# A change to a kernel

A Trainium2 kernel in raw Bass. Each change is traced through the code before it is run; then its result is given, and at the end why.

## The inputs

From the reference program:

~~~python
kernel_name = 'mk_adaln_ffn_d2_seqx_r8_d9a4bb'
~~~

The reference program's inputs, by name, type and shape:

~~~text
x: float32 [16, 128, 128]
itok_B_0_8: int32 [16]
itok_B_0_15: int32 [16]
L0_cond_W1: float32 [10, 128, 32]
L0_cond_b1: float32 [10, 32]
L0_cond_W2: float32 [10, 32, 128]
L0_cond_b2: float32 [10, 128]
L0_cond_gamma: float32 [10, 128]
L0_cond_beta: float32 [10, 128]
L0_ffn_wqkv: float32 [2, 128, 1536]
L0_ffn_q_scale: float32 [2, 64]
L0_ffn_k_scale: float32 [2, 64]
L0_ffn_wo: float32 [2, 512, 128]
L0_ffn_ln_g: float32 [2, 128]
L0_ffn_ln_b: float32 [2, 128]
L0_ffn_w1: float32 [2, 128, 682]
L0_ffn_b1: float32 [2, 682]
L0_ffn_w2: float32 [2, 341, 128]
L0_ffn_b2: float32 [2, 128]
L1_cond_weights: float32 [16, 128, 128]
L1_cond_b: float32 [16, 128]
L1_ffn_W_fc: float32 [512, 128]
L1_ffn_ln_w: float32 [512]
L1_ffn_ln_b: float32 [512]
L1_ffn_W_proj: float32 [128, 512]
~~~

## The kernel

This version passes the check below. Parts that the changes do not touch are left out, as marked.

~~~python
from contextlib import ExitStack
import numpy as np
import concourse.bass as bass
from concourse import mybir
F32 = mybir.dt.float32
BF16 = mybir.dt.bfloat16
I32 = mybir.dt.int32
F32R = mybir.dt.float32r
ACT = mybir.ActivationFunctionType
ALU = mybir.AluOpType
AX = mybir.AxisListType
P = 128
SEQS, TOK, DIM = 16, 128, 128
HALF = DIM // 2
HEADS, HD = 8, 64
INNER = HEADS * HD
DEPTH = 2
HID = int(DIM * 4 * 2 / 3)
NCH = 3
CH = -(-HID // NCH)
CHUNKS = [(c * CH, min(CH, HID - c * CH)) for c in range(NCH)]
ADIM = 32
FC = 512
W2_AT, GAMMA_AT, BETA_AT, B1_AT, COND = ADIM, ADIM + DIM, ADIM + DIM + 1, ADIM + DIM + 2, ADIM + DIM + 3
GSEQ = 4
GROUPS = SEQS // GSEQ
GTOK = GSEQ * TOK
SKEW = 130
WINDOW = 64
QK_SCALE = 8.0
LN_EPS = 1e-5
RSQRT_MAGIC = float(0x5F3759DF)
NEWTON = 3
RSQRT_OPS = 1 + 3 * NEWTON
class Chain:
    def __init__(self, eng, sem, base):
        self.eng, self.sem, self.base, self.n = eng, sem, base, 0
    def add(self, instruction):
        instruction.then_inc(self.sem, 1)
        self.n += 1
    def wait(self, upto=None):
        self.eng.wait_ge(self.sem, self.base + (self.n if upto is None else upto))
def rsqrt(vec, chain, x, y, t, between=iter(())):
    def wait():
        upto = chain.n
        next(between, None)
        chain.wait(upto)
    chain.add(vec.tensor_scalar(y.bitcast(I32), x.bitcast(I32), -0.5, RSQRT_MAGIC, ALU.mult, ALU.add))
    for _ in range(NEWTON):
# ... lines 50 to 52 left out
        chain.add(vec.scalar_tensor_tensor(out=t, in0=t, scalar=-0.5, in1=x, op0=ALU.mult, op1=ALU.mult))
        wait()
        chain.add(vec.scalar_tensor_tensor(out=y, in0=t, scalar=1.5, in1=y, op0=ALU.add, op1=ALU.mult))
    chain.wait()
def product(pe, out, left, right):
    (lh, ll), (rh, rl) = left, right
    pe.matmul(out, lh, rh, start=True, stop=False)
    pe.matmul(out, lh, rl, start=False, stop=False)
    return pe.matmul(out, ll, rh, start=False, stop=True)
def at_least(eng, sem, value):
    if not isinstance(value, int) or value > 0:
        eng.wait_ge(sem, value)
class StageSemaphores:
    def __init__(self, nc, ctx):
        self.nc, self.ctx, self.made = nc, ctx, {}
    def __call__(self, name):
        if name not in self.made:
            self.made[name] = self.ctx.enter_context(self.nc.semaphore(name))
        return self.made[name]
    def clear(self, eng):
        for made in self.made.values():
            eng.sem_clear(made)
class Memory:
    def __init__(self, nc, ctx):
        def sb(name, shape, dt=F32):
            return ctx.enter_context(nc.sbuf_tensor(name, shape, dt))
        self.bank = ctx.enter_context(nc.psum_tensor("bank", [P, 8, 512], F32))
# ... lines 80 to 91 left out
        self.mv = sb("mv", [P, SEQS, 2])
        self.ve = sb("ve", [P, SEQS])
        self.rstd = sb("rstd", [P, SEQS])
# ... lines 95 to 97 left out
        self.cwc = sb("cwc", [P, SEQS, DIM + 1])
        self.wqkv = sb("wqkv", [P, DEPTH, 3 * INNER])
        self.wqkv2 = [sb(f"wqkv_{k}", [P, DEPTH, 3 * INNER], F32R) for k in ("hi", "lo")]
        self.wo = sb("wo", [P, DEPTH, INNER // P, DIM])
        self.w1 = sb("w1", [P, DEPTH, 2 * HID])
        self.w1s = [sb(f"w1_{k}", [P, DEPTH, 2 * HID], F32R) for k in ("hi", "lo")]
# ... lines 104 to 111 left out
        self.wfT = sb("wfT", [P, FC], F32R)
# ... lines 113 to 116 left out
def prepare_and_adapt(nc, m, a, upcoming):
    with ExitStack() as ctx:
        sem = lambda name: ctx.enter_context(nc.semaphore(name))
        sb = lambda name, shape: ctx.enter_context(nc.sbuf_tensor(name, shape, F32))
# ... lines 121 to 134 left out
        mv = sb("c_mv", [P, SEQS, 2])
        ve = sb("c_ve", [P, SEQS])
        rstd = sb("c_rstd", [P, SEQS])
        tmp = sb("c_tmp", [P, SEQS])
        PX, PH, PA, PN = 0, 2, 4, 6
        block = ctx.enter_context(nc.Block())
        def load_cond(eng, g, j):
            s = GSEQ * g + j
            lang = eng.value_load(m.idx[0:1, 0, s:s + 1], min_val=0, max_val=9)
            eng.dma_start(m.cond[:, s:s + 1, :], a["cond"][bass.ds(lang, 1), :, :].rearrange("o p n -> p o n"))\
                .then_inc(cond_loaded[g][j // 2], 16)
        def to_residual(scale_bias, g):
            for j in range(GSEQ):
                s = GSEQ * g + j
                for k in range(2):
                    rows = slice(k * HALF, (k + 1) * HALF)
                    last = scale_bias(m.res[rows, s, k:k + TOK], m.bank[rows, PN + g % 2, j * P:(j + 1) * P],
                                      m.cond[rows, s, GAMMA_AT:GAMMA_AT + 1], m.cond[rows, s, BETA_AT:BETA_AT + 1])
            return last
        @block.sync
        def _(sp):
            sp.dma_start(m.idx[:, :, :], a["idx"].rearrange("k (o s) -> o k s", o=1)).then_inc(idx_loaded, 16)
            sp.dma_start(m.ident[:, :], a["ident"]).then_inc(const_loaded, 16)
            sp.wait_ge(idx_loaded, 16)
            for g in range(GROUPS):
                for j in range(2):
                    load_cond(sp, g, j)
            sp.dma_start(m.wqkv[:, :, :], a["wqkv"].rearrange("l p n -> p l n")).then_inc(qkv_loaded, 16)
            for dst, name in ((m.mask[:, :], "mask"), (m.rope[:, :, :, :], "rope")):
                sp.dma_start(dst, a[name]).then_inc(table_loaded, 16)
            sp.dma_start(m.qks[:, :, :, :].rearrange("p l t d -> p (l t d)"),
                         a["qks"].partition_broadcast(P)).then_inc(table_loaded, 16)
            sp.dma_start(m.w1[:, :, :], a["w1"].rearrange("l p n -> p l n")).then_inc(w1_loaded, 16)
            for k, name in enumerate(("ln_g0", "ln_b0", "b2")):
                sp.dma_start(m.cols[:, k, :], a[name].rearrange("l p -> p l"),
                             allow_slow_non_contiguous=True).then_inc(w1_loaded, 16)
            for c, (at, n) in enumerate(CHUNKS):
                for half in range(2):
                    sp.dma_start(m.b1[0:n, :, half * NCH + c],
                                 a["b1"][:, half * HID + at:half * HID + at + n].rearrange("l p -> p l"),
                                 allow_slow_non_contiguous=True).then_inc(w1_loaded, 16)
            sp.dma_start(m.wo[:, :, :, :], a["wo"].rearrange("l (c p) n -> p l c n", p=P)).then_inc(rest_loaded, 16)
            for c, (at, n) in enumerate(CHUNKS):
                sp.dma_start(m.w2[0:n, :, c, :], a["w2"][:, at:at + n, :].rearrange("l p n -> p l n"))\
                    .then_inc(rest_loaded, 16)
            for k, name in enumerate(("ln_w", "ln_b")):
                sp.dma_start(m.ln1[:, k, :], a[name].rearrange("(c p) -> p c", p=P),
                             allow_slow_non_contiguous=True).then_inc(rest_loaded, 16)
            sp.wait_ge(rest_loaded, 16 * (3 + NCH))
        @block.gpsimd
        def _(pool):
            pool.memset(m.ones[:, :], 1.0).then_inc(filled, 1)
            pool.wait_ge(idx_loaded, 16)
            for g in range(GROUPS):
                for j in range(2, GSEQ):
                    load_cond(pool, g, j)
                if g == 0:
                    pool.wait_ge(filled, 1)
                    pool.memset(m.res[:, :, :], 0.0).then_inc(filled, 1)
            for layer in range(DEPTH):
                pool.wait_ge(split, layer + 1)
                at_least(pool, split_lo, layer)
                pool.tensor_tensor(m.wqkv2[1][:, layer, :], m.wqkv[:, layer, :],
                                   m.wqkv2[0][:, layer, :].bitcast(F32), ALU.subtract).then_inc(split_lo, 1)
            for layer in range(DEPTH):
                pool.wait_ge(w1_hi, layer + 1)
                pool.wait_ge(split_lo, DEPTH + layer)
                pool.tensor_tensor(m.w1s[1][:, layer, :], m.w1[:, layer, :], m.w1s[0][:, layer, :].bitcast(F32),
                                   ALU.subtract).then_inc(split_lo, 1)
            pool.wait_ge(split_lo, 2 * DEPTH)
            Attention.first_step(upcoming.gpsimd(pool))
        @block.tensor
        def _(pe):
            def turn_x(g):
                pe.wait_ge(x_loaded[g], 16)
                at_least(pe, xt_sb, g - 1)
                for j in range(GSEQ):
                    mm = pe.transpose(m.bank[:, PX + g % 2, j * P:(j + 1) * P], m.x_in[:, GSEQ * g + j, :],
                                      m.ident[:, :])
                mm.then_inc(xt_mm, 1)
            def down_project(g):
                pe.wait_ge(xt_sb, g + 1)
                for loaded in cond_loaded[g]:
                    pe.wait_ge(loaded, 16 * GSEQ // 2)
                at_least(pe, h1_sb, g - 1)
                for j in range(GSEQ):
                    mm = pe.matmul(m.bank[0:ADIM, PH + g % 2, j * P:(j + 1) * P], m.cond[:, GSEQ * g + j, 0:ADIM],
                                   m.xT[:, GSEQ * g + j, :], start=True, stop=True)
                mm.then_inc(h1_mm, 1)
            def up_project(g):
                pe.wait_ge(h1_sb, g + 1)
                at_least(pe, sum_sb, g - 1)
                for j in range(GSEQ):
                    mm = pe.matmul(m.bank[:, PA + g % 2, j * P:(j + 1) * P], h1[:, g % 2, j, :],
                                   m.cond[0:ADIM + 1, GSEQ * g + j, W2_AT:W2_AT + DIM], start=True, stop=True)
                mm.then_inc(ad_mm, 1)
            def turn_back(g):
                pe.wait_ge(xn_sb, g + 1)
                at_least(pe, res_sb, g - 1)
                for j in range(GSEQ):
                    mm = pe.transpose(m.bank[:, PN + g % 2, j * P:(j + 1) * P], xr[:, GSEQ * g + j, :],
                                      m.ident[:, :])
                mm.then_inc(xn_mm, 1)
# ... lines 238 to 241 left out
            pe.wait_ge(sums, 2)
            pe.matmul(m.bank[:, PN, 0:2], m.ones[:, :], m.absum[:, :], start=True, stop=True).then_inc(sum_all, 1)
            down_project(0)
            turn_x(2)
# ... lines 246 to 276 left out
        def _(act):
            for g in range(GROUPS):
                act.dma_start(m.x_in[:, GSEQ * g:GSEQ * (g + 1), :],
                              a["x"][GSEQ * g:GSEQ * (g + 1), :, :].rearrange("s t d -> t s d"))\
                    .then_inc(x_loaded[g], 16)
            act.dma_start(m.wf[:, 0, :].rearrange("p (c n) -> p c n", c=4),
                          a["W_fc"].rearrange("(c p) n -> p c n", p=P)).then_inc(tern_loaded, 16)
            act.dma_start(m.wf[:, 1, :], a["W_proj"]).then_inc(tern_loaded, 16)
            def copy_x(g):
                act.wait_ge(xt_mm, g + 1)
                act.copy(m.xT[:, GSEQ * g:GSEQ * (g + 1), :].rearrange("p s t -> p (s t)"),
                         m.bank[:, PX + g % 2, :]).then_inc(xt_sb, 1)
            def relu(g):
                act.wait_ge(h1_mm, g + 1)
                at_least(act, ad_mm, g - 1)
                for j in range(GSEQ):
                    last = act.activation(h1[0:ADIM, g % 2, j, :], m.bank[0:ADIM, PH + g % 2, j * P:(j + 1) * P],
                                          ACT.Relu, bias=m.cond[0:ADIM, GSEQ * g + j, B1_AT:B1_AT + 1])
                last.then_inc(h1_sb, 1)
            def residual_of(g):
                act.wait_ge(xn_mm, g + 1)
                to_residual(lambda dst, src, gamma, beta: act.activation(dst, src, ACT.Identity, scale=gamma,
                                                                         bias=beta), g).then_inc(res_sb, 1)
            copy_x(0)
            copy_x(1)
            relu(0)
            copy_x(2)
            relu(1)
            copy_x(3)
            relu(2)
            relu(3)
            act.wait_ge(qkv_loaded, 16)
            for layer in range(DEPTH):
                act.copy(m.wqkv2[0][:, layer, :], m.wqkv[:, layer, :]).then_inc(split, 1)
            act.wait_ge(turned, 1)
            act.copy(m.wfT[:, :], m.bank[:, PX, :])
            act.copy(m.wpT[:, :, :].rearrange("p c n -> p (c n)"), m.bank[:, PX + 1, :])
            act.wait_ge(filled, 2)
            residual_of(0)
            act.wait_ge(res_sb, 1)
            upcoming.split_hi(act)
            act.wait_ge(res_sb, 2)
            residual_of(2)
            for layer in range(DEPTH):
                act.wait_ge(scaled, layer + 1)
                act.copy(m.w1s[0][:, layer, :], m.w1[:, layer, :]).then_inc(w1_hi, 1)
            Attention.first_step(upcoming.scalar(act))
        @block.vector
        def _(dve):
# ... lines 326 to 342 left out
            for k in range(2):
                last = vec.scalar_tensor_tensor(out=m.wf[:, k, :], in0=m.wf[:, k, :], scalar=m.thr[:, k:k + 1],
                                                in1=m.wneg[:, k, :], op0=ALU.is_gt, op1=ALU.subtract)
            last.then_inc(ternary, 1)
            norm_chain = Chain(dve, stat_steps, 0)
            def add_adapter(g):
                dve.wait_ge(ad_mm, g + 1)
                s = slice(GSEQ * g, GSEQ * (g + 1))
                vec.tensor_tensor(xr[:, s, :].rearrange("p s t -> p (s t)"), m.bank[:, PA + g % 2, :],
                                  m.x_in[:, s, :].rearrange("p s t -> p (s t)"), ALU.add).then_inc(sum_sb, 1)
                dve.wait_ge(sum_sb, g + 1)
                row_stats(vec, norm_chain, xr[:, s, :], stats[:, s, :])
            def normalise(g):
                s = slice(GSEQ * g, GSEQ * (g + 2))
                inverse_deviation(vec, norm_chain, stats[:, s, :], mv[:, s, :], ve[:, s], rstd[:, s], tmp[:, s],
                                  DIM)
                for h in (g, g + 1):
                    for t in range(GSEQ * h, GSEQ * (h + 1)):
                        last = vec.tensor_scalar(xr[:, t, :], xr[:, t, :], mv[:, t, 0:1], rstd[:, t:t + 1],
                                                 ALU.subtract, ALU.mult)
                    last.then_inc(xn_sb, 1)
            def residual_of(g):
                dve.wait_ge(xn_mm, g + 1)
                dve.wait_ge(res_sb, g)
                to_residual(lambda dst, src, gamma, beta: vec.tensor_scalar(dst, src, gamma, beta,
                                                                            ALU.mult, ALU.add), g)\
                    .then_inc(res_sb, 1)
# ... lines 370 to 379 left out
            for layer in range(DEPTH):
                for k in range(2):
                    vec.tensor_tensor(m.tab[:, layer, k, :, :], m.rope[:, k, :, :], m.qks[:, layer, :, :],
                                      ALU.mult).then_inc(tables, 1)
            upcoming.split_lo(dve)
            residual_of(1)
            dve.wait_ge(b1_mm, 1)
            for layer in range(DEPTH):
                vec.tensor_scalar(m.w1[:, layer, :], m.w1[:, layer, :], m.cols[:, 0, layer:layer + 1],
                                  None, ALU.mult).then_inc(scaled, 1)
                for k in range(2 * NCH):
                    n = CHUNKS[k % NCH][1]
# ... lines 392 to 397 left out
def row_stats(vec, chain, rows, stats):
    for j in range(rows.shape[1]):
        chain.add(vec.bn_stats(stats[:, j, :], rows[:, j, :]))
def inverse_deviation(vec, chain, stats, mv, ve, rstd, tmp, width, between=iter(())):
    chain.wait()
    (me, qe), (mo, qo) = ((stats[:, :, 3 * k + 1], stats[:, :, 3 * k + 2]) for k in range(2))
    mean = mv[:, :, 0]
    chain.add(vec.tensor_tensor(mean, me, mo, ALU.add))
    chain.add(vec.tensor_tensor(tmp, me, mo, ALU.subtract))
    chain.add(vec.tensor_tensor(ve, qe, qo, ALU.add))
    upto = chain.n
    next(between, None)
    chain.wait(upto)
    chain.add(vec.tensor_scalar(mean, mean, 0.5, None, ALU.mult))
    chain.add(vec.scalar_tensor_tensor(out=tmp, in0=tmp, scalar=0.25, in1=tmp, op0=ALU.mult, op1=ALU.mult))
    chain.add(vec.tensor_scalar(ve, ve, 1.0 / width, LN_EPS, ALU.mult, ALU.add))
    upto = chain.n
    next(between, None)
    chain.wait(upto)
    chain.add(vec.tensor_tensor(ve, ve, tmp, ALU.add))
    upto = chain.n
    next(between, None)
    chain.wait(upto)
    rsqrt(vec, chain, ve, rstd, tmp, between)
def group_rows(m, bank):
    return m.bank[:, bank, :].rearrange("p (s d) -> p s d", s=GSEQ)
def turn_rows(pe, m, g, bank):
    for j in range(GSEQ):
        mm = pe.transpose(m.bank[:, bank, j * P:(j + 1) * P], m.res[:, GSEQ * g + j, 0:TOK], m.ident[:, :])
    return mm
def pair_deviation(vec, chain, m, g, between=iter(())):
    s = slice(GSEQ * g, GSEQ * (g + 2))
    inverse_deviation(vec, chain, m.stats[:, s, :], m.mv[:, s, :], m.ve[:, s], m.rstd[:, s], m.tmp[:, s], DIM,
                      between)
def normalise_rows(vec, m, g, bank):
    for j in range(GSEQ):
        s = GSEQ * g + j
        last = vec.tensor_scalar(m.hn[:, s, :], group_rows(m, bank)[:, j, :], m.mv[:, s, 0:1], m.rstd[:, s:s + 1],
                                 ALU.subtract, ALU.mult)
    return last
class AttentionBuffers:
    def __init__(self, nc, ctx):
        def sb(name, shape, dt=F32):
            return ctx.enter_context(nc.sbuf_tensor(name, shape, dt))
        self.hf, self.hv = ([sb(f"{name}_{k}", [P, TOK], F32R) for k in ("hi", "lo")] for name in ("hf", "hv"))
        self.v = sb("v", [P, INNER])
        self.sq, self.ta, self.tb, self.rot = (sb(name, [P, 2 * HEADS, HD]) for name in ("sq", "ta", "tb", "rot"))
        self.ssq, self.ny, self.nt, self.inv = (sb(name, [P, 2 * HEADS]) for name in ("ssq", "ny", "nt", "inv"))
        self.qkT = sb("qkT", [P, 2, 4, TOK])
        self.oT = sb("oT", [P, 4, TOK])
        self.scale, self.mx, self.shift = (sb(name, [P, 2, 4]) for name in ("scale", "mx", "shift"))
        self.prob, self.pT = (sb(name, [P, HEADS, TOK]) for name in ("prob", "pT"))
        self.total, self.tinv = (sb(name, [P, HEADS]) for name in ("total", "tinv"))
class Attention:
    def __init__(self, nc, ctx, m, buf, layer):
        sem = lambda name: ctx.enter_context(nc.semaphore(f"{name}{layer}"))
# ... lines 454 to 465 left out
        scale, mx, shift, prob, pT, total, tinv = (buf.scale, buf.mx, buf.shift, buf.prob, buf.pT, buf.total,
                                                   buf.tinv)
        QK, PV, PS, PT, PO = 0, 2, 3, 5, 7
        norm_n = 2 + 3 * NEWTON
        norm_step = [sem(f"norm_step{k}_") for k in range(norm_n)]
        def residual(s):
            return m.res[:, bass.ds(s, 1), 0:TOK].rearrange("p o t -> p (o t)")
        def split_hi(act):
            act.copy(hf[0][:, :], m.res[:, 0, 0:TOK]).then_inc(front_hi, 1)
        def split_lo(dve):
            dve.wait_ge(front_hi, 1)
            nc.vector.tensor_tensor(hf[1][:, :], m.res[:, 0, 0:TOK], hf[0][:, :].bitcast(F32), ALU.subtract)\
                .then_inc(front_staged, 1)
# ... lines 479 to 543 left out
        def scalar(act):
            def exps(heads):
                for h in heads:
                    last = act.activation(prob[:, h, :], m.bank[:, PS + h // 4, (h % 4) * P:(h % 4 + 1) * P],
                                          ACT.Exp, bias=shift[:, h // 4, h % 4:h % 4 + 1],
                                          scale=scale[:, h // 4, h % 4:h % 4 + 1], accum_out=total[:, h:h + 1])
                return last
            def leading(s, part, last_use, made):
                at_least(act, last_use, s)
                act.copy(part[:, :], residual(s)).then_inc(made, 1)
            def step(i, front, middle, current, back):
                if back:
                    at_least(act, out_mm, i - 1)
                    for half in range(2):
                        act.wait_ge(probT_mm, 2 * i - 1 + half)
                        act.copy(pT[:, 4 * half:4 * half + 4, :].rearrange("p h t -> p (h t)"),
                                 m.bank[:, PT + half, :]).then_inc(probT_sb, 1)
                if current:
                    act.wait_ge(shift_ready, i + 1)
# ... lines 563 to 585 left out
            return step
        def gpsimd(pool):
            def step(i, front, middle, current, back):
                if middle:
                    pool.wait_ge(norm_ready, i + 2)
                    pool.wait_ge(pool_steps, 2 * i + 4)
                    pool.tensor_tensor(rot[:, HEADS:, :], rot[:, HEADS:, :],
                                       inv[:, HEADS:].unsqueeze(2).broadcast_to([P, HEADS, HD]), ALU.mult).then_inc(rotated, 1)
                if current:
                    for half in range(2):
# ... lines 596 to 607 left out
        def vector(dve):
            vec = nc.vector
            def remainder(s, parts, hi_made, made):
                dve.wait_ge(hi_made, s + 1)
                vec.tensor_tensor(parts[1][:, :], residual(s), parts[0][:, :].bitcast(F32), ALU.subtract)\
                    .then_inc(made, 1)
            def rotate(n):
                return vec.tensor_tensor(
                    (ta, tb)[n][:, :, :].rearrange("p (k h) d -> p k h d", k=2),
                    m.bank[:, QK:QK + 2, :].rearrange("p k (h d) -> p k h d", d=HD),
                    m.tab[:, layer, n, :, :].unsqueeze(2).broadcast_to([P, 2, HEADS, HD]), ALU.mult)
            def invert(s, half):
                heads = slice(4 * half, 4 * half + 4)
                dve.wait_ge(prob_sb, 2 * s + 1 + half)
                at_least(dve, prob_ok, 2 * s - 1 + half)
                vec.reciprocal(tinv[:, heads], total[:, heads]).then_inc(inv_ready, 1)
# ... lines 624 to 645 left out
            def add_output(s, k):
                dve.wait_ge(y_mm, s + 1)
                rows = slice(k * HALF, (k + 1) * HALF)
                r = m.res[rows, bass.ds(s, 1), k:k + TOK].rearrange("p o t -> p (o t)")
                return vec.tensor_tensor(r, m.bank[rows, PO, 0:TOK], r, ALU.add)
            def step(i, front, middle, current, back):
# ... lines 652 to 668 left out
                if current:
                    vec.tensor_scalar(scale[:, :, :], inv[:, 0:HEADS].rearrange("p (c r) -> p r c", r=2),
                                      QK_SCALE, None, ALU.mult).then_inc(max_steps, 1)
                if middle:
                    norm(i + 1, 4)
                if current:
                    dve.wait_ge(max_steps, 2 * i + 2)
                    vec.scalar_tensor_tensor(out=shift[:, :, :], in0=mx[:, :, :], scalar=-1.0, in1=scale[:, :, :],
                                             op0=ALU.mult, op1=ALU.mult).then_inc(shift_ready, 1)
                if middle:
                    norm(i + 1, 5)
# ... lines 680 to 722 left out
    def first_step(step):
        step(-2, True, False, False, False)
    @staticmethod
    def later_steps(eng, step):
        for i in range(-1, 2):
            step(i, True, i >= -1, i >= 0, i >= 1)
        with eng.Fori(2, SEQS - 3) as i:
            step(i, True, True, True, True)
        for i in range(SEQS - 3, SEQS + 1):
            step(i, i < SEQS - 2, i < SEQS - 1, i < SEQS, True)
# ... lines 733 to 735 left out
            def _(sp):
                if self.layer > 0:
                    idle_sems.clear(sp)
                else:
                    with sp.Fori(0, SEQS) as s:
                        subject = sp.value_load(m.idx[0:1, 1, bass.ds(s, 1)], min_val=0, max_val=15)
                        sp.dma_start(m.cwc[:, bass.ds(s, 1), :],
                                     a["cwc"][bass.ds(subject, 1), :, :].rearrange("o p n -> p o n"))\
                            .then_inc(self.map_loaded, 16)
                    sp.wait_ge(self.map_loaded, 16 * SEQS)
            @block.tensor
            def _(pe):
                self.later_steps(pe, self.tensor(pe))
            @block.scalar
            def _(act):
                self.later_steps(act, self.scalar(act))
            @block.gpsimd
            def _(pool):
                self.later_steps(pool, self.gpsimd(pool))
            @block.vector
            def _(dve):
                self.later_steps(dve, self.vector(dve))
def add_x(eng, m, g):
    seqs = slice(GSEQ * g, GSEQ * (g + 1))
    for k in range(2):
        rows = slice(k * HALF, (k + 1) * HALF)
        last = eng.tensor_tensor(m.x1T[rows, seqs, :], m.res[rows, seqs, k:k + TOK], m.xT[rows, seqs, :], ALU.add)
    return last
def gated_ffn(nc, m, layer, sem, upcoming):
    with ExitStack() as ctx:
        sb = lambda name, shape, dt=F32: ctx.enter_context(nc.sbuf_tensor(f"{name}{layer}", shape, dt))
        rows_mm, norm_ok, turn_mm, turn_hi, turn_lo, up_mm, gelu_sb, gate_sb = (
            sem(s) for s in ("f_rows_mm", "f_norm_ok", "f_turn_mm", "f_turn_hi", "f_turn_lo",
                             "f_up_mm", "f_gelu_sb", "f_gate_sb"))
        down_mm, res_ok, x1_ok, steps_sem = (sem(s) for s in ("f_down_mm", "f_res_ok", "f_x1_ok", "f_steps"))
        hT = [sb(f"f_hT_{k}", [P, 2, GTOK], F32R) for k in ("hi", "lo")]
        gelu = sb("f_gelu", [CH, 2, GTOK])
        u = sb("f_u", [CH, 2, NCH, GTOK])
        PR, PT, PU, PD = {2: 0, 3: 7}, 1, (2, 4), (6, 7)
        block = ctx.enter_context(nc.Block())
        @block.gpsimd
        def _(pool):
            if upcoming:
                Attention.first_step(upcoming.gpsimd(pool))
            if layer + 1 == DEPTH:
                for g in range(GROUPS - 1):
                    pool.wait_ge(res_ok, g + 1)
                    at_least(pool, x1_ok, g)
                    add_x(pool, m, g).then_inc(x1_ok, 1)
        @block.tensor
        def _(pe):
            def turn(g):
                at_least(pe, norm_ok, g - 1)
                at_least(pe, turn_lo, g)
                for j in range(GSEQ):
                    mm = pe.transpose(m.bank[:, PT, j * P:(j + 1) * P], m.hn[:, GSEQ * g + j, :], m.ident[:, :])
                mm.then_inc(turn_mm, 1)
            def up(g, c):
                n_chunk = NCH * g + c
                pe.wait_ge(turn_lo, g + 1)
                at_least(pe, gate_sb, n_chunk - 1)
                at, n = CHUNKS[c]
                for half in range(2):
                    cols = slice(half * HID + at, half * HID + at + n)
                    mm = product(pe, m.bank[0:n, PU[n_chunk % 2] + half, :],
                                 [w[:, layer, cols] for w in m.w1s], [h[:, g % 2, :] for h in hT])
                mm.then_inc(up_mm, 1)
            def down(g):
                if g == 1:
                    pe.wait_ge(norm_ok, 2)
                at_least(pe, res_ok, g - 1)
                for c, (at, n) in enumerate(CHUNKS):
                    pe.wait_ge(gate_sb, NCH * g + c + 1)
                    mm = pe.matmul(m.bank[:, PD[g % 2], :], m.w2[0:n, layer, c, :], u[0:n, g % 2, c, :],
                                   start=(c == 0), stop=(c == NCH - 1))
                mm.then_inc(down_mm, 1)
            turn(0)
            for g in PR:
                turn_rows(pe, m, g, PR[g]).then_inc(rows_mm, 1)
            for g in range(GROUPS):
                up(g, 0)
                if g > 0:
                    down(g - 1)
                if g + 1 < GROUPS:
                    turn(g + 1)
                elif upcoming:
                    Attention.first_step(upcoming.tensor(pe))
                for c in range(1, NCH):
                    up(g, c)
            down(GROUPS - 1)
        @block.scalar
        def _(act):
            def leading(g):
                act.wait_ge(turn_mm, g + 1)
                at_least(act, up_mm, NCH * (g - 1))
                act.copy(hT[0][:, g % 2, :], m.bank[:, PT, :]).then_inc(turn_hi, 1)
            leading(0)
            for g in range(GROUPS):
                for c, (_, n) in enumerate(CHUNKS):
                    if upcoming and g == GROUPS - 1 and c == 0:
                        act.wait_ge(res_ok, 1)
                        upcoming.split_hi(act)
                    n_chunk = NCH * g + c
                    act.wait_ge(up_mm, n_chunk + 1)
                    at_least(act, gate_sb, n_chunk - 1)
                    act.activation(gelu[0:n, n_chunk % 2, :], m.bank[0:n, PU[n_chunk % 2] + 1, :], ACT.Gelu,
                                   bias=m.b1eff[0:n, layer, NCH + c:NCH + c + 1]).then_inc(gelu_sb, 1)
                    if c == 0 and g + 1 < GROUPS:
                        leading(g + 1)
            if upcoming:
                Attention.first_step(upcoming.scalar(act))
        @block.vector
        def _(dve):
            vec = nc.vector
            def remainder(g):
                dve.wait_ge(turn_hi, g + 1)
                vec.tensor_tensor(hT[1][:, g % 2, :], m.bank[:, PT, :], hT[0][:, g % 2, :].bitcast(F32),
                                  ALU.subtract).then_inc(turn_lo, 1)
            def add_output(g):
                dve.wait_ge(down_mm, g + 1)
                for k in range(2):
                    rows = slice(k * HALF, (k + 1) * HALF)
                    r = m.res[rows, GSEQ * g:GSEQ * (g + 1), k:k + TOK]
                    last = vec.scalar_tensor_tensor(
                        out=r, in0=m.bank[rows, PD[g % 2], :].rearrange("p (s t) -> p s t", s=GSEQ),
                        scalar=m.cols[rows, 2, layer:layer + 1], in1=r, op0=ALU.add, op1=ALU.add)
                last.then_inc(res_ok, 1)
            def gates(g):
                for c, (_, n) in enumerate(CHUNKS):
                    n_chunk = NCH * g + c
                    dve.wait_ge(gelu_sb, n_chunk + 1)
                    at_least(dve, down_mm, g - 1)
                    vec.scalar_tensor_tensor(out=u[0:n, g % 2, c, :], in0=m.bank[0:n, PU[n_chunk % 2], :],
                                             scalar=m.b1eff[0:n, layer, c:c + 1], in1=gelu[0:n, n_chunk % 2, :],
                                             op0=ALU.add, op1=ALU.mult).then_inc(gate_sb, 1)
                    if c == 0 and g + 1 < GROUPS:
                        remainder(g + 1)
                    yield
            chain = Chain(dve, steps_sem, 0)
            remainder(0)
            for g in PR:
                dve.wait_ge(rows_mm, g - 1)
                row_stats(vec, chain, group_rows(m, PR[g]), m.stats[:, GSEQ * g:GSEQ * (g + 1), :])
            first = gates(0)
            next(first)
            pair_deviation(vec, chain, m, 2, first)
            for g in PR:
                normalise_rows(vec, m, g, PR[g]).then_inc(norm_ok, 1)
            for g in range(1, GROUPS - 1):
                for _ in gates(g):
                    pass
                add_output(g - 1)
            if upcoming:
                upcoming.split_lo(dve)
            last = gates(GROUPS - 1)
            next(last)
            add_output(GROUPS - 2)
            for _ in last:
                pass
            if upcoming:
                Attention.first_step(upcoming.vector(dve))
            add_output(GROUPS - 1)
def ternary_mlp(nc, m, a, out):
    with ExitStack() as ctx:
        sem = lambda name: ctx.enter_context(nc.semaphore(name))
        sb = lambda name, shape, dt=F32: ctx.enter_context(nc.sbuf_tensor(name, shape, dt))
        x1_ok, cond_mm, cond_hi, cond_lo, fc_mm, gelu_sb, norm_dve, coef_ready, norm_act = (
            sem(s) for s in ("l_x1_ok", "l_cond_mm", "l_cond_hi", "l_cond_lo", "l_fc_mm",
                             "l_gelu_sb", "l_norm_dve", "l_coef_ready", "l_norm_act"))
        turn_mm, turn_sb, proj_mm, sum_ok, back_mm, back_sb, steps_sem = (
            sem(s) for s in ("l_turn_mm", "l_turn_sb", "l_proj_mm", "l_sum_ok", "l_back_mm", "l_back_sb",
                             "l_steps"))
        stored = [sem(f"l_stored{half}") for half in range(2)]
        cT = [sb(f"l_cT_{k}", [P, 2, GSEQ, TOK], F32R) for k in ("hi", "lo")]
        gl = sb("l_gl", [P, SEQS, FC])
        gT = sb("l_gT", [P, 2, FC // P, GTOK])
        oT = sb("l_oT", [P, 2, GTOK])
        o = sb("l_o", [P, 2, GTOK])
        stats = sb("l_stats", [P, SEQS, 6])
        mv = sb("l_mv", [P, SEQS, 2])
        ve = sb("l_ve", [P, SEQS])
        rstd = sb("l_rstd", [P, SEQS])
        tmp = sb("l_tmp", [P, SEQS])
        offset = sb("l_offset", [P, SEQS])
        last_group = GROUPS - 1
        PC, PF, PT, PP, PB = (0, 7), (1, 2), (3, 4), (5, 0), 6
        block = ctx.enter_context(nc.Block())
        def seqs(g):
            return slice(GSEQ * g, GSEQ * (g + 1))
        @block.sync
        def _(sp):
            for g in range(GROUPS):
                sp.wait_ge(back_sb, g + 1)
                sp.dma_start(out[seqs(g), :, :].rearrange("s t d -> t s d"),
                             o[:, g % 2, :].rearrange("p (s d) -> p s d", s=GSEQ)).then_inc(stored[g % 2], 16)
            for half in stored:
                sp.wait_ge(half, 16 * GROUPS // 2)
        @block.tensor
        def _(pe):
            def up(g):
                if g == last_group:
                    pe.wait_ge(x1_ok, 1)
                at_least(pe, cond_lo, g - 1)
                for j in range(GSEQ):
                    mm = pe.matmul(m.bank[:, PC[g % 2], j * P:(j + 1) * P], m.cwc[:, GSEQ * g + j, 0:DIM],
                                   m.x1T[:, GSEQ * g + j, :], start=True, stop=True)
                mm.then_inc(cond_mm, 1)
            def fc(g):
                pe.wait_ge(cond_lo, g + 1)
                for j in range(GSEQ):
                    at_least(pe, gelu_sb, GSEQ * g + j - 1)
                    pe.matmul(m.bank[:, PF[j % 2], :], cT[0][:, g % 2, j, :], m.wfT[:, :], start=True, stop=False)
                    pe.matmul(m.bank[:, PF[j % 2], :], cT[1][:, g % 2, j, :], m.wfT[:, :], start=False, stop=True)\
                        .then_inc(fc_mm, 1)
            def turn(g, c):
                pe.wait_ge(norm_dve, g + 1)
                at_least(pe, norm_act, g)
                at_least(pe, turn_sb, 4 * g + c - 1)
                for j in range(GSEQ):
                    mm = pe.transpose(m.bank[:, PT[c % 2], j * P:(j + 1) * P],
                                      gl[:, GSEQ * g + j, c * P:(c + 1) * P], m.ident[:, :])
                mm.then_inc(turn_mm, 1)
            def down(g, c):
                if c == 0:
                    at_least(pe, sum_ok, g - 1)
                pe.wait_ge(turn_sb, 4 * g + c + 1)
                mm = pe.matmul(m.bank[:, PP[g % 2], :], m.wpT[:, c, :], gT[:, g % 2, c, :],
                               start=(c == 0), stop=(c == 3))
                if c == 3:
                    mm.then_inc(proj_mm, 1)
            def back(g):
                pe.wait_ge(sum_ok, g + 1)
                at_least(pe, back_sb, g)
                for j in range(GSEQ):
                    mm = pe.transpose(m.bank[:, PB, j * P:(j + 1) * P], oT[:, g % 2, j * P:(j + 1) * P],
                                      m.ident[:, :])
                mm.then_inc(back_mm, 1)
            up(0)
            up(1)
            fc(0)
            up(2)
            fc(1)
            up(3)
            fc(2)
            fc(3)
            for c in range(4):
                turn(0, c)
            for c in range(4):
                down(0, c)
            for c in range(4):
                turn(1, c)
            for g in range(1, GROUPS):
                for c in range(4):
                    if g < last_group:
                        turn(g + 1, c)
                    down(g, c)
                    if c == 0:
                        back(g - 1)
            back(last_group)
        @block.scalar
        def _(act):
            def leading(g):
                act.wait_ge(cond_mm, g + 1)
                at_least(act, fc_mm, GSEQ * (g - 1))
                for j in range(GSEQ):
                    last = act.activation(cT[0][:, g % 2, j, :], m.bank[:, PC[g % 2], j * P:(j + 1) * P],
                                          ACT.Identity, bias=m.cwc[:, GSEQ * g + j, DIM:DIM + 1])
                last.then_inc(cond_hi, 1)
            def gelu(g):
                for j in range(GSEQ):
                    act.wait_ge(fc_mm, GSEQ * g + j + 1)
                    act.activation(gl[:, GSEQ * g + j, :], m.bank[:, PF[j % 2], :], ACT.Gelu).then_inc(gelu_sb, 1)
            def scaled(g, c):
                act.wait_ge(turn_mm, 4 * g + c + 1)
                if c == 0:
                    at_least(act, proj_mm, g - 1)
                act.activation(gT[:, g % 2, c, :], m.bank[:, PT[c % 2], :], ACT.Identity,
                               scale=m.ln1[:, 0, c:c + 1], bias=m.ln1[:, 1, c:c + 1]).then_inc(turn_sb, 1)
            def output(g):
                act.wait_ge(back_mm, g + 1)
                at_least(act, stored[g % 2], 16 * (g // 2))
                act.copy(o[:, g % 2, :], m.bank[:, PB, :]).then_inc(back_sb, 1)
            leading(0)
            leading(1)
            gelu(0)
            leading(2)
            gelu(1)
            leading(3)
            gelu(2)
            gelu(3)
            for g in range(GROUPS):
                for c in range(4):
                    scaled(g, c)
                    if c == 1 and g > 1:
                        output(g - 2)
                if g < last_group:
                    act.wait_ge(coef_ready, g + 1)
                    for s in range(GSEQ * (g + 1) + GSEQ // 2, GSEQ * (g + 2)):
                        last = act.activation(gl[:, s, :], gl[:, s, :], ACT.Identity,
                                              scale=rstd[:, s:s + 1], bias=offset[:, s:s + 1])
                    last.then_inc(norm_act, 1)
            output(last_group - 1)
            output(last_group)
        @block.vector
        def _(dve):
            vec = nc.vector
            chain = Chain(dve, steps_sem, 0)
            def remainder(g):
                dve.wait_ge(cond_hi, g + 1)
                for j in range(GSEQ):
                    last = vec.scalar_tensor_tensor(
                        out=cT[1][:, g % 2, j, :], in0=m.bank[:, PC[g % 2], j * P:(j + 1) * P],
                        scalar=m.cwc[:, GSEQ * g + j, DIM:DIM + 1], in1=cT[0][:, g % 2, j, :].bitcast(F32),
                        op0=ALU.add, op1=ALU.subtract)
                last.then_inc(cond_lo, 1)
            def statistics(g):
                for s in range(GSEQ * g, GSEQ * (g + 1)):
                    dve.wait_ge(gelu_sb, s + 1)
                    row_stats(vec, chain, gl[:, s:s + 1, :], stats[:, s:s + 1, :])
                    yield
            def coefficients(g, between=iter(())):
                s = seqs(g)
                inverse_deviation(vec, chain, stats[:, s, :], mv[:, s, :], ve[:, s], rstd[:, s], tmp[:, s], FC,
                                  between)
                if g > 0:
                    vec.scalar_tensor_tensor(out=offset[:, s], in0=mv[:, s, 0], scalar=-1.0, in1=rstd[:, s],
                                             op0=ALU.mult, op1=ALU.mult).then_inc(coef_ready, 1)
            def normalise(g, count=GSEQ):
                for s in range(GSEQ * g, GSEQ * g + count):
                    last = vec.tensor_scalar(gl[:, s, :], gl[:, s, :], mv[:, s, 0:1], rstd[:, s:s + 1],
                                             ALU.subtract, ALU.mult)
                last.then_inc(norm_dve, 1)
            def add_projection(g):
                dve.wait_ge(proj_mm, g + 1)
                at_least(dve, back_mm, g - 1)
                vec.tensor_tensor(oT[:, g % 2, :], m.bank[:, PP[g % 2], :],
                                  m.x1T[:, seqs(g), :].rearrange("p s t -> p (s t)"), ALU.add).then_inc(sum_ok, 1)
            add_x(vec, m, last_group).then_inc(x1_ok, 1)
            remainder(0)
            remainder(1)
            for _ in statistics(0):
                pass
            remainder(2)
            def statistics_and_remainder():
                yield from statistics(1)
                yield remainder(3)
            coefficients(0, statistics_and_remainder())
            normalise(0)
            coefficients(1, statistics(2))
            normalise(1, GSEQ // 2)
            coefficients(2, statistics(3))
            normalise(2, GSEQ // 2)
            add_projection(0)
            coefficients(3)
            normalise(3, GSEQ // 2)
            for g in range(1, GROUPS):
                add_projection(g)
def program(nc, a, out):
    with ExitStack() as ctx:
        m = Memory(nc, ctx)
        ffn_sems = StageSemaphores(nc, ctx)
        with ExitStack() as layers:
            buf = AttentionBuffers(nc, layers)
            attentions = [Attention(nc, layers, m, buf, layer) for layer in range(DEPTH)]
            prepare_and_adapt(nc, m, a, attentions[0])
            for layer in range(DEPTH):
                attentions[layer].run(nc, m, a, ffn_sems)
                gated_ffn(nc, m, layer, ffn_sems, attentions[layer + 1] if layer + 1 < DEPTH else None)
        ternary_mlp(nc, m, a, out)
def shape_constants():
    i, j = np.arange(TOK)[:, None], np.arange(TOK)[None, :]
    masked = (i < j) | (i > j + WINDOW)
    mask = np.where(masked, -1e30, 0.0).astype(np.float32)
    half = np.arange(0, HD, 2, dtype=np.float32)
    inv_freq = (1.0 / np.float32(10000.0) ** (half / HD)).astype(np.float32)
    t = np.arange(TOK, dtype=np.float32)
    freqs = (t[:, None] * inv_freq[None, :]).astype(np.float32)
    base = ((half + 0.4 * HD) / (1.4 * HD)).astype(np.float32)
    power = ((t - TOK // 2) / float(WINDOW // 2)).astype(np.float32)
    xpos = (base[None, :] ** power[:, None]).astype(np.float32)
    two = lambda z: np.concatenate([z, z], axis=-1)
# ... lines 1117 to 1124 left out
def kernel(**inputs):
# ... lines 1126 to 1129 left out
    cond[:, :, 0:ADIM] = x["L0_cond_W1"]
    cond[:, 0:ADIM, W2_AT:W2_AT + DIM] = x["L0_cond_W2"]
    cond[:, ADIM, W2_AT:W2_AT + DIM] = x["L0_cond_b2"]
    cond[:, :, GAMMA_AT] = x["L0_cond_gamma"]
    cond[:, :, BETA_AT] = x["L0_cond_beta"]
    cond[:, 0:ADIM, B1_AT] = x["L0_cond_b1"]
    arrays = {
        "x": x["x"], "idx": np.stack([x["itok_B_0_8"], x["itok_B_0_15"]]), "cond": cond,
        "cwc": np.concatenate([x["L1_cond_weights"], x["L1_cond_b"][:, :, None]], axis=2),
        "wqkv": x["L0_ffn_wqkv"], "wo": x["L0_ffn_wo"], "w1": x["L0_ffn_w1"], "w2": x["L0_ffn_w2"],
        "b1": x["L0_ffn_b1"], "b2": x["L0_ffn_b2"], "ln_g0": x["L0_ffn_ln_g"], "ln_b0": x["L0_ffn_ln_b"],
# ... lines 1141 to 1143 left out
    arrays |= shape_constants()
    nc = bacc.Bacc("TRN2", target_bir_lowering=False, num_devices=1)
    feed, aps = {}, {}
    for name, value in arrays.items():
        value = np.ascontiguousarray(value)
        feed[f"in_{name}"] = value
        aps[name] = nc.dram_tensor(f"in_{name}", value.shape, mybir.dt.from_np(value.dtype),
                                   kind="ExternalInput").ap()
    out = nc.dram_tensor("out_0", (SEQS, TOK, DIM), F32, kind="ExternalOutput").ap()
# ... lines 1153 to 1155 left out
~~~

## The check

Each version is built for the chip and then run in the instruction-level simulator with its race detector on. The run must end, and the outputs must be finite and agree with the reference within bounds. A version can fail by a data race, a semaphore race, a deadlock, NaN or inf, wrong values, a read of memory that it has not written, or a refusal by the build. The simulator fills memory that was never written with NaN and refuses most reads of bytes that still belong to an earlier tile.

## Change 1, to the kernel above

~~~diff
--- before.py
+++ after.py
@@ -899,26 +899,28 @@
     with ExitStack() as ctx:
         sem = lambda name: ctx.enter_context(nc.semaphore(name))
         sb = lambda name, shape, dt=F32: ctx.enter_context(nc.sbuf_tensor(name, shape, dt))
-        x1_ok, cond_mm, cond_hi, cond_lo, fc_mm, gelu_sb, norm_dve, coef_ready, norm_act = (
+        x1_ok, cond_mm, cond_hi, cond_lo, fc_mm, gelu_sb, norm_dve, norm_pool = (
             sem(s) for s in ("l_x1_ok", "l_cond_mm", "l_cond_hi", "l_cond_lo", "l_fc_mm",
-                             "l_gelu_sb", "l_norm_dve", "l_coef_ready", "l_norm_act"))
+                             "l_gelu_sb", "l_norm_dve", "l_norm_pool"))
         turn_mm, turn_sb, proj_mm, sum_ok, back_mm, back_sb, steps_sem = (
             sem(s) for s in ("l_turn_mm", "l_turn_sb", "l_proj_mm", "l_sum_ok", "l_back_mm", "l_back_sb",
                              "l_steps"))
         stored = [sem(f"l_stored{half}") for half in range(2)]
-        cT = [sb(f"l_cT_{k}", [P, 2, GSEQ, TOK], F32R) for k in ("hi", "lo")]
+        cT = [sb(f"l_cT_{k}", [P, SEQS, TOK], F32R) for k in ("hi", "lo")]
         gl = sb("l_gl", [P, SEQS, FC])
         gT = sb("l_gT", [P, 2, FC // P, GTOK])
         oT = sb("l_oT", [P, 2, GTOK])
-        o = sb("l_o", [P, 2, GTOK])
+        o = gl[:, 0:2, :]
         stats = sb("l_stats", [P, SEQS, 6])
         mv = sb("l_mv", [P, SEQS, 2])
         ve = sb("l_ve", [P, SEQS])
         rstd = sb("l_rstd", [P, SEQS])
         tmp = sb("l_tmp", [P, SEQS])
-        offset = sb("l_offset", [P, SEQS])
         last_group = GROUPS - 1
-        PC, PF, PT, PP, PB = (0, 7), (1, 2), (3, 4), (5, 0), 6
+        POOL_ROWS = GSEQ // 2
+        coefficient_steps = []
+        PC, PF = (0, 7, 3, 4), (1, 2, 5, 6)
+        PT, PP, PB = (3, 4), (5, 0), 6
         block = ctx.enter_context(nc.Block())
         def seqs(g):
             return slice(GSEQ * g, GSEQ * (g + 1))
@@ -935,21 +937,21 @@
             def up(g):
                 if g == last_group:
                     pe.wait_ge(x1_ok, 1)
-                at_least(pe, cond_lo, g - 1)
                 for j in range(GSEQ):
-                    mm = pe.matmul(m.bank[:, PC[g % 2], j * P:(j + 1) * P], m.cwc[:, GSEQ * g + j, 0:DIM],
+                    mm = pe.matmul(m.bank[:, PC[g], j * P:(j + 1) * P], m.cwc[:, GSEQ * g + j, 0:DIM],
                                    m.x1T[:, GSEQ * g + j, :], start=True, stop=True)
                 mm.then_inc(cond_mm, 1)
             def fc(g):
-                pe.wait_ge(cond_lo, g + 1)
-                for j in range(GSEQ):
-                    at_least(pe, gelu_sb, GSEQ * g + j - 1)
-                    pe.matmul(m.bank[:, PF[j % 2], :], cT[0][:, g % 2, j, :], m.wfT[:, :], start=True, stop=False)
-                    pe.matmul(m.bank[:, PF[j % 2], :], cT[1][:, g % 2, j, :], m.wfT[:, :], start=False, stop=True)\
+                for s in range(GSEQ * g, GSEQ * (g + 1)):
+                    pe.wait_ge(cond_lo, s + 1)
+                    at_least(pe, gelu_sb, s + 1 - len(PF))
+                    bank = m.bank[:, PF[s % len(PF)], :]
+                    pe.matmul(bank, cT[0][:, s, :], m.wfT[:, :], start=True, stop=False)
+                    pe.matmul(bank, cT[1][:, s, :], m.wfT[:, :], start=False, stop=True)\
                         .then_inc(fc_mm, 1)
             def turn(g, c):
                 pe.wait_ge(norm_dve, g + 1)
-                at_least(pe, norm_act, g)
+                pe.wait_ge(norm_pool, g + 1)
                 at_least(pe, turn_sb, 4 * g + c - 1)
                 for j in range(GSEQ):
                     mm = pe.transpose(m.bank[:, PT[c % 2], j * P:(j + 1) * P],
@@ -970,16 +972,13 @@
                     mm = pe.transpose(m.bank[:, PB, j * P:(j + 1) * P], oT[:, g % 2, j * P:(j + 1) * P],
                                       m.ident[:, :])
                 mm.then_inc(back_mm, 1)
-            up(0)
-            up(1)
-            fc(0)
-            up(2)
-            fc(1)
-            up(3)
-            fc(2)
-            fc(3)
+            for g in range(GROUPS):
+                up(g)
+            for g in range(GROUPS):
+                fc(g)
             for c in range(4):
                 turn(0, c)
+            pe.wait_ge(gelu_sb, SEQS)
             for c in range(4):
                 down(0, c)
             for c in range(4):
@@ -996,15 +995,14 @@
         def _(act):
             def leading(g):
                 act.wait_ge(cond_mm, g + 1)
-                at_least(act, fc_mm, GSEQ * (g - 1))
                 for j in range(GSEQ):
-                    last = act.activation(cT[0][:, g % 2, j, :], m.bank[:, PC[g % 2], j * P:(j + 1) * P],
-                                          ACT.Identity, bias=m.cwc[:, GSEQ * g + j, DIM:DIM + 1])
-                last.then_inc(cond_hi, 1)
+                    s = GSEQ * g + j
+                    act.activation(cT[0][:, s, :], m.bank[:, PC[g], j * P:(j + 1) * P], ACT.Identity,
+                                   bias=m.cwc[:, s, DIM:DIM + 1]).then_inc(cond_hi, 1)
             def gelu(g):
                 for j in range(GSEQ):
                     act.wait_ge(fc_mm, GSEQ * g + j + 1)
-                    act.activation(gl[:, GSEQ * g + j, :], m.bank[:, PF[j % 2], :], ACT.Gelu).then_inc(gelu_sb, 1)
+                    act.activation(gl[:, GSEQ * g + j, :], m.bank[:, PF[j % len(PF)], :], ACT.Gelu).then_inc(gelu_sb, 1)
             def scaled(g, c):
                 act.wait_ge(turn_mm, 4 * g + c + 1)
                 if c == 0:
@@ -1028,12 +1026,6 @@
                     scaled(g, c)
                     if c == 1 and g > 1:
                         output(g - 2)
-                if g < last_group:
-                    act.wait_ge(coef_ready, g + 1)
-                    for s in range(GSEQ * (g + 1) + GSEQ // 2, GSEQ * (g + 2)):
-                        last = act.activation(gl[:, s, :], gl[:, s, :], ACT.Identity,
-                                              scale=rstd[:, s:s + 1], bias=offset[:, s:s + 1])
-                    last.then_inc(norm_act, 1)
             output(last_group - 1)
             output(last_group)
         @block.vector
@@ -1041,13 +1033,13 @@
             vec = nc.vector
             chain = Chain(dve, steps_sem, 0)
             def remainder(g):
-                dve.wait_ge(cond_hi, g + 1)
                 for j in range(GSEQ):
-                    last = vec.scalar_tensor_tensor(
-                        out=cT[1][:, g % 2, j, :], in0=m.bank[:, PC[g % 2], j * P:(j + 1) * P],
-                        scalar=m.cwc[:, GSEQ * g + j, DIM:DIM + 1], in1=cT[0][:, g % 2, j, :].bitcast(F32),
-                        op0=ALU.add, op1=ALU.subtract)
-                last.then_inc(cond_lo, 1)
+                    s = GSEQ * g + j
+                    dve.wait_ge(cond_hi, s + 1)
+                    vec.scalar_tensor_tensor(
+                        out=cT[1][:, s, :], in0=m.bank[:, PC[g], j * P:(j + 1) * P],
+                        scalar=m.cwc[:, s, DIM:DIM + 1], in1=cT[0][:, s, :].bitcast(F32),
+                        op0=ALU.add, op1=ALU.subtract).then_inc(cond_lo, 1)
             def statistics(g):
                 for s in range(GSEQ * g, GSEQ * (g + 1)):
                     dve.wait_ge(gelu_sb, s + 1)
@@ -1057,11 +1049,9 @@
                 s = seqs(g)
                 inverse_deviation(vec, chain, stats[:, s, :], mv[:, s, :], ve[:, s], rstd[:, s], tmp[:, s], FC,
                                   between)
-                if g > 0:
-                    vec.scalar_tensor_tensor(out=offset[:, s], in0=mv[:, s, 0], scalar=-1.0, in1=rstd[:, s],
-                                             op0=ALU.mult, op1=ALU.mult).then_inc(coef_ready, 1)
-            def normalise(g, count=GSEQ):
-                for s in range(GSEQ * g, GSEQ * g + count):
+                coefficient_steps.append(chain.n)
+            def normalise(g):
+                for s in range(GSEQ * g + POOL_ROWS, GSEQ * (g + 1)):
                     last = vec.tensor_scalar(gl[:, s, :], gl[:, s, :], mv[:, s, 0:1], rstd[:, s:s + 1],
                                              ALU.subtract, ALU.mult)
                 last.then_inc(norm_dve, 1)
@@ -1082,14 +1072,22 @@
             coefficients(0, statistics_and_remainder())
             normalise(0)
             coefficients(1, statistics(2))
-            normalise(1, GSEQ // 2)
+            normalise(1)
             coefficients(2, statistics(3))
-            normalise(2, GSEQ // 2)
+            normalise(2)
+            coefficients(3)
+            normalise(3)
             add_projection(0)
-            coefficients(3)
-            normalise(3, GSEQ // 2)
             for g in range(1, GROUPS):
                 add_projection(g)
+        @block.gpsimd
+        def _(pool):
+            for g in range(GROUPS):
+                pool.wait_ge(steps_sem, coefficient_steps[g])
+                for s in range(GSEQ * g, GSEQ * g + POOL_ROWS):
+                    last = pool.tensor_scalar(gl[:, s, :], gl[:, s, :], mv[:, s, 0:1], rstd[:, s:s + 1],
+                                              ALU.subtract, ALU.mult)
+                last.then_inc(norm_pool, 1)
 def program(nc, a, out):
     with ExitStack() as ctx:
         m = Memory(nc, ctx)
~~~

### Trace

1. Hunks, in order, all in `ternary_mlp`.
- Semaphores: `coef_ready` and `norm_act` are removed, `norm_pool` is added. `cT` becomes `[P, SEQS, TOK]`, `o` aliases `gl[:, 0:2, :]`, `offset` is removed. Banks: `PC = (0, 7, 3, 4)`, `PF = (1, 2, 5, 6)`, `PT = (3, 4)`, `PP = (5, 0)`, `PB = 6`.
- PE: `up` loses its `cond_lo` wait and uses `PC[g]`. `fc` waits per sequence. `turn` waits on `norm_pool`.
- PE order: four `up`, four `fc`, `turn(0, c)`, a new `gelu_sb >= 16` wait.
- ScalarE: `leading` loses its `fc_mm` wait and increments `cond_hi` per sequence. `gelu` reads `PF[j % 4]`.
- The ScalarE normalisation block is removed with its `coef_ready` wait.
- VectorE: `remainder` waits on `cond_hi` per sequence and increments `cond_lo` per sequence.
- `coefficients` records `chain.n`. `normalise` covers rows 2 and 3 of each group.
- `add_projection(0)` moves after `normalise(3)`. A new GpSimd block normalises rows 0 and 1.

2. Space. Each `cT` tensor grows from 2·4·128·4 = 4096 to 16·128·4 = 8192 bytes, adding 8192 for both. `o` (4096) and `offset` (64) go, a net 4032 bytes per partition. Most `Memory` allocations are left out, so no total can be formed. This stage runs after `AttentionBuffers` is released.

3. Build-time items. `coefficient_steps[g]` is read in the GpSimd block, which is written after the vector block that appends four values. The block machinery is not printed. The pool `tensor_scalar` has only SBUF operands, so the ban on GpSimd touching PSUM is respected. `o[:, g % 2, :]` is 512 floats, since `FC` and `GTOK` are both 512.

4. `up(g)` without waits. Banks 0, 7, 3, 4 are each written once by `up`, so no earlier reader in this stage exists. `x1T` of group 3 is still guarded by `pe.wait_ge(x1_ok, 1)`. `cT` has one slot per sequence, so dropping `fc_mm` from `leading` removes a wait for a reuse that no longer happens.

5. `leading` against `remainder` on `PC[g]`. In the passing code VectorE waits `cond_hi >= g + 1`, raised on the last of ScalarE's four reads of the bank. Now ScalarE issues four activations on `m.bank[:, PC[g], j * P:(j + 1) * P]`, each with `.then_inc(cond_hi, 1)`, and VectorE runs `dve.wait_ge(cond_hi, s + 1)` before reading `in0=m.bank[:, PC[g], j * P:(j + 1) * P]`.
- g = 0, j = 0: `cond_hi` reaches 1 after ScalarE reads bank 0, columns 0–127. VectorE then reads bank 0, columns 0–127. ScalarE's next activation reads bank 0, columns 128–255, all 128 partitions.
- j = 1 and j = 2 repeat this: VectorE on columns 128–255 beside ScalarE on 256–383, then 256–383 beside 384–511.
- j = 3: `cond_hi >= 4` means ScalarE has left bank 0.
- g = 1 (bank 7, values 5 to 7), g = 2 (bank 3, values 9 to 11) and g = 3 (bank 4, values 13 to 15) have the same shape.

Does anything hold ScalarE's j = 1 read until VectorE's j = 0 read finishes, or the reverse? `leading` has one wait, `act.wait_ge(cond_mm, g + 1)`, before its loop. `cond_lo` is waited on only by the PE. VectorE's j = 0 read needs only `cond_hi >= 1`, and its earlier `add_x` has no wait on ScalarE. The Trainium skill, "PSUM — Partial Sum Buffer", states that two different engines on one bank and quadrant collide, a ScalarE read with a VectorE read included and at disjoint columns too, and that guarding must be by bank, not address. These two reads are unordered on every schedule: a PSUM bank conflict in bank 0.

6. `fc(g)` on `PF`. `cond_lo >= s + 1` follows `cond_hi >= s + 1`, so both `cT` halves are written. s = 0..3 write banks 1, 2, 5, 6 with no `gelu_sb` wait (values −3 to 0). s = 4 waits `gelu_sb >= 1` for bank 1, and s = 15 waits 12 for bank 6, last read at s = 11. `gelu` reads `PF[j % 4]`, equal to `PF[s % 4]`. These banks are disjoint from `PC`.

7. Deadlock. All four `up` need only `x1_ok`. ScalarE: `leading(0)`, `leading(1)`, `gelu(0)` needs `fc_mm` 1–4, which need `cond_lo` 1–4 from `remainder(0)`. `remainder(2)` follows `statistics(0)` and needs `leading(2)`, issued after `gelu(0)`. `remainder(3)` follows `statistics(1)` and needs `leading(3)`, issued after `gelu(1)`, which needs only `cond_lo` 8. `inverse_deviation` alone calls `next(between)` three times and the printed `rsqrt` loop three more, enough for five yields. No cycle appears.

8. Bank reuse later. `turn(0, c)` writes banks 3 and 4 after `fc(3)` waited `cond_lo >= 16`, so all `PC` reads are complete. `down(0)` writes bank 5 after `pe.wait_ge(gelu_sb, SEQS)`, which also covers bank 6 for `back(0)`. `down(1)` writes bank 0, free since `cond_lo` 4. `at_least(pe, sum_ok, g - 1)` still protects `PP` for g = 2 and 3.

9. GpSimd normalisation. The recorded `chain.n` counts through the last `rsqrt` instruction writing `rstd`, and `steps_sem` has one incrementing engine. Interleaved statistics are added before that last instruction. The `bn_stats` reads of group g precede `inverse_deviation`'s opening `chain.wait()`, and each follows `gelu_sb >= s + 1`. Pool writes rows 4g and 4g+1, VectorE rows 4g+2 and 4g+3. Each Q7 core works on its own partitions. `turn` waits `norm_dve` and `norm_pool` at g + 1, and each reaches 4.

10. The alias `o`. `output(0)` writes `gl` row 0 after `back_mm >= 1`. `back(0)` is issued after all `turn(0, c)`, whose completion ScalarE observed through `turn_mm` in `scaled(0, c)`. Those transposes followed the pool writes. `output(1)` writes row 1 under the same history. `output(2)` and `output(3)` wait `stored[g % 2] >= 16`. Later turns read rows 4 and above, so the alias is ordered.

11. Moved `add_projection(0)`. `coefficients(3)` and `normalise(3)` need only gelu results, all produced before the PE reaches `down(0)`. `back(0)` waits `sum_ok >= 1`, which arrives without depending on `turn(3)`.

12. Weighing. Space, counts, bank reuse, the pool block and the alias close. The one open fault is step 5: ScalarE and VectorE read `PC[0]` together with no ordering between sequences j and j + 1. The pair is unordered on every schedule and is met at the start of the stage. The remaining doubt is whether the detector flags a read against a read at different columns. The forecast is a data race by PSUM bank conflict.

Verdict before the run: it fails with a data race (chance of passing: 30 in 100).

### Result

The version failed with a data race.

~~~text
PsumBankConflict: PSUM bank conflict (core 0): DVE READ(bank) and the earlier Activation READ(bank) both use PSUM bank 0, partitions 0-31, and nothing orders them: the earlier instruction is Activation instruction #564 and engine DVE is only synchronized with Activation instructions through #561.
Prior Instruction I-3863 : ACT Activation out=[dt.float32r@l_cT_hi_set+384:[[2048, 128], [1, 128]]] in=[dt.float32@bank_set+384:[[4096, 128], [1, 128]], dt.float32@cwc_set+515:[[2064, 128], [1, 1]], 1, 0] func=ActivationFunctionType.Identity  update:S[l_cond_hi]++1
Current Instruction I-3960 : DVE TensorScalarPtr wait:S[l_cond_hi]>=1 out=[dt.float32r@l_cT_lo_set:[[2048, 128], [1, 128]]] in=[dt.float32@bank_set:[[4096, 128], [1, 128]], dt.float32@cwc_set+128:[[2064, 128], [1, 1]], dt.float32@l_cT_hi_set:[[2048, 128], [1, 128]]] op0=AluOpType.add reverse0=False op1=AluOpType.subtract reverse1=False apply_transpose=False is_tensor_scalar_addr=False is_scalar_tensor_tensor=True is_tensor_tensor_scan=False negate_second_output=False  update:S[l_cond_lo]++1
~~~

## Trying a fix

Step 5 found this fault: Activation #564 is the j = 3 read of bank 0 (`bank_set+384`), while the first `remainder(0)` read waits `l_cond_hi>=1`, reaching only #561. VectorE must wait for the group's fourth `cond_hi` increment; waiting there keeps ScalarE unstalled and the per-sequence `cond_lo` handoff intact.

~~~diff
--- before.py
+++ after.py
@@ -1034,7 +1034,7 @@
             chain = Chain(dve, steps_sem, 0)
             def remainder(g):
+                dve.wait_ge(cond_hi, GSEQ * (g + 1))
                 for j in range(GSEQ):
                     s = GSEQ * g + j
-                    dve.wait_ge(cond_hi, s + 1)
                     vec.scalar_tensor_tensor(
                         out=cT[1][:, s, :], in0=m.bank[:, PC[g], j * P:(j + 1) * P],
~~~

The waits become 4, 8, 12 and 16, one per bank of `PC`, so ScalarE has left the bank before VectorE's first read. `leading(g)` needs only `cond_mm`, and its place between the `gelu` calls needs no later remainder, so no cycle arises. No space is added. Later turns of banks 0, 3 and 4 already follow `cond_lo`. What remains is a fault hidden behind this one, in the GpSimd rows or the `o` alias; both trace as ordered. Chance of passing: 88 in 100.

The patched version passed the check.

The run confirms that waiting for the bank's fourth `cond_hi` increment suffices; the patched version was not run on a chip. This cures the fault and adds no order beyond the bank rule. It gives up VectorE starting a group while ScalarE still reads its bank; `cond_lo` stays per sequence. In the forecast, "turns of banks 0, 3 and 4" means their later uses: `turn` takes banks 3 and 4, and `down(1)` takes bank 0.

## Why change 1 failed

The rule that decides the case comes from the Trainium skill, "PSUM — Partial Sum Buffer": two engines on one bank and quadrant collide, read against read and at disjoint columns included. Before the change, `last.then_inc(cond_hi, 1)` and `dve.wait_ge(cond_hi, g + 1)` protected these reads. A chip would be harmed where the reads overlap in time: that page reports status 1004 and mostly wrong data for colliding readers (not run on a chip).

The trace in hindsight. Step 5 decided it. It walked the adjacent pairs j and j + 1; the message names a wider pair from the same missing order. Step 2 could not form a space total, step 3 relied on unprinted block machinery, and step 7 counted yields with part of `rsqrt` left out. The patched version leaves these unchanged and passed, which settles them for the build and the simulator. The doubt in step 12 is settled: the detector flags read against read at different columns.

To carry over. When a change makes a semaphore count per slice instead of per PSUM bank, check whether the waiting engine can now touch the bank while another engine still has later slices of it to access in the same quadrant. Reads against reads at disjoint columns count.
